# A change to a kernel

A Trainium2 kernel in raw Bass. Each change is traced through the code before it is run; then its result is given, and at the end why.

## The inputs

From the reference program:

~~~python
kernel_name = 'mk_adj_ffn_d1_adj_r2_e4d03a'
~~~

The reference program's inputs, by name, type and shape:

~~~text
x: float32 [16, 512, 256]
adj: float32 [16, 512, 512]
L0_gnn_W1: float32 [512, 256]
L0_gnn_b1: float32 [512]
L0_gnn_gamma: float32 [512]
L0_gnn_beta: float32 [512]
L0_gnn_W2: float32 [256, 512]
L0_gnn_b2: float32 [256]
L0_ffn_weight: float32 [256, 256]
~~~

## The kernel

This version passes the check below. Parts that the changes do not touch are left out, as marked.

~~~python
import concourse.bass as bass
from concourse import mybir
from concourse.alu_op_type import AluOpType as ALU
from contextlib import ExitStack
def adjacency_gnn_then_fp8_ffn(nc, x, adj, W1, b1, gamma, beta, W2, b2, ffn_w, out):
    FP32, FP16, BF16, U32 = mybir.dt.float32, mybir.dt.float16, mybir.dt.bfloat16, mybir.dt.uint32
    ACT = mybir.ActivationFunctionType
    AX = mybir.AxisListType
    PART = 128
    G, C, D = x.shape
    F = W1.shape[0]
    TILES, DT, FT = C // PART, D // PART, F // PART
# ... lines 13 to 33 left out
    U_STRIDE = D + 2
# ... lines 35 to 38 left out
    with ExitStack() as ctx:
# ... lines 40 to 45 left out
        def small(*shape):
            size = 1
            for s in shape:
                size *= s
            at, taken[0] = taken[0], taken[0] + size
            part = rows[:, at:at + size]
            return part if len(shape) == 1 else part.rearrange("p (a b) -> p a b", b=shape[1])
        x1 = sb("x1", [PART, G, TILES, D], FP32)
        v = sb("v", [PART, G, TILES, D], FP32)
        w1_hi = sb("w1_hi", [PART, DT, F], FP16)
        w1_lo = sb("w1_lo", [PART, DT, F], FP16)
        w2_hi = sb("w2_hi", [PART, FT, D], FP16)
        w2_lo = sb("w2_lo", [PART, FT, D], FP16)
        wq = sb("wq", [PART, DT, D], BF16)
        b1_all = sb("b1_all", [PART, F], FP32)
        b2_all = sb("b2_all", [PART, D], FP32)
        beta_w2 = sb("beta_w2", [PART, D], FP32)
        ident = sb("ident", [PART, PART], FP32)
        edge_w = sb("edge_w", [PART, TILES, G, W_PAD], BF16)
        H = [sb(f"H{s}", [PART, TILES, C], FP16) for s in range(SLOTS)]
        HT = [sb(f"HT{s}", [PART, TILES, TILES, PART], FP16) for s in range(SLOTS)]
        u = sb("u", [PART, TILES, D], FP32)
        u_hi = sb("u_hi", [PART, TILES, U_STRIDE], FP16)
        u_lo = sb("u_lo", [PART, TILES, D], FP16)
        m_hi = sb("m_hi", [PART, TILES, D], FP16)
        m_lo = sb("m_lo", [PART, TILES, D], FP16)
        z_hi = sb("z_hi", [PART, DT, C], FP16)
        z_lo = sb("z_lo", [PART, DT, C], FP16)
        h = sb("h", [PART, TILES, F], FP32)
        r_parts = sb("r_parts", [PART, 2, TILES, F], FP16)
# ... lines 76 to 88 stand in the diff
        dinv_first, dinv1, dinv2 = small(TILES), small(TILES), [small(TILES) for p in range(2)]
        row_bound, h_scale, scale_sq, eps_row = small(TILES), small(TILES), small(TILES), small(TILES)
        h_sum, h_neg_mean, h_sq, h_var, h_rstd = small(TILES), small(TILES), small(TILES), small(TILES), small(TILES)
        v_six, v_mv = small(TILES, 6), small(TILES, 2)
        v_var, v_rstd, v_neg_mean, v_shift = small(TILES), small(TILES), small(TILES), small(TILES)
        v_amax = small(G + 1)
        w_amax, w_amax_all, w_safe, w_pow2, w_inv, w_mul = small(4), small(4), small(4), small(4), small(4), small(4)
        dinv_mul, bias_mul, bias_col, bias_floor = small(2), small(1), small(DT), small(2)
        w2_sum, w2_neg_mean = small(DT), small(DT)
        ffn_scale = small(12)
        early_v = v[:, G - 8:G - 2, :, :].rearrange("p g k d -> p (g k d)")
        w1_raw = early_v[:, 0:1024].rearrange("p (k d) -> p k d", k=FT)
        w2_raw = early_v[:, 1024:2048].rearrange("p (k f) -> p k f", k=DT)
        gamma_row, beta_row = early_v[:, 2048:2560], early_v[:, 2560:3072]
        edge_rows = early_v[:, 3072:3584]
        edge_cols, edge_rest, edge_rest2 = (early_v[:, 3584 + 64 * i:3648 + 64 * i].rearrange("p (k g) -> p k g", k=TILES) for i in range(3))
        ffn_raw, wq_in, wq_rounder, wq_sum = (early_v[:, 3776 + 512 * i:4288 + 512 * i] for i in range(4))
        early_x = x1[:, G - 4:G, :, :].rearrange("p g k d -> p (g k d)")
        w1T_raw = early_x[:, 0:1024].rearrange("p (k f) -> p k f", k=DT)
        w2T_raw = early_x[:, 1024:2048].rearrange("p (k d) -> p k d", k=FT)
        w2g = early_x[:, 2048:3072].rearrange("p (k f) -> p k f", k=DT)
# ... lines 110 to 114 left out
        psum = ctx.enter_context(nc.psum_tensor("banks", [PART, 8, 512], FP32))
        bank = [psum[:, i, :] for i in range(8)]
# ... lines 117 to 121 left out
        def p_bank(n, j):
            return bank[roles(n)[0][j]]
        def d_bank(n):
            return bank[roles(n)[1]]
        def z_bank(n, k):
            return bank[roles(n)[2][k]]
        def xw_bank(n, q):
            p, d, z, w = roles(n)
            return bank[(w, p[0])[q]]
        def a_bank(n, t):
            p, d, z, w = roles(n)
            return bank[(p[1], p[2], p[3], z[0])[t]]
        def p2_bank(n, j):
            p, d, z, w = roles(n)
            return bank[(z[1], w, p[0], d)[j]]
        o_bank = a_bank
        edge_bank, amax_bank = bank[7], bank[7]
        w1T_banks = [bank[5], bank[6]]
# ... lines 140 to 145 stand in the diff
        x_in = [sem(f"x_in{i}") for i in range(4)]
        adj_fetched = sem("adj_fetched")
        HT_in = [sem(f"HT_in{s}") for s in range(SLOTS)]
        rT_hi_in = [sem(f"rT_hi_in{t}") for t in range(TILES)]
        rT_lo_in = [sem(f"rT_lo_in{t}") for t in range(TILES)]
        w1_in, w2_in, gamma_in, beta_in, b1_in, b2_in, ffn_in, edge_in = (
            sem("w1_in"), sem("w2_in"), sem("gamma_in"), sem("beta_in"), sem("b1_in"), sem("b2_in"), sem("ffn_in"), sem("edge_in"))
        ident_zero, ident_done, consts_done = sem("ident_zero"), sem("ident_done"), sem("consts_done")
        edge_rows_zero, edge_rows_T, edge_copied, edge_w_done, setup_vec = (
            sem("edge_rows_zero"), sem("edge_rows_T"), sem("edge_copied"), sem("edge_w_done"), sem("setup_vec"))
        w1_T, w1T_copied, w1_hi_done, w1_done = sem("w1_T"), sem("w1T_copied"), sem("w1_hi_done"), sem("w1_done")
        w2g_done, w2b_done, w2_sum_done, w2_mean_done, w2c_done, bias_col_done = (
            sem("w2g_done"), sem("w2b_done"), sem("w2_sum_done"), sem("w2_mean_done"), sem("w2c_done"), sem("bias_col_done"))
        amax_rows, amax_T, w2_amax_rows, w2_amax_T, scales_done, bias_floor_done = (
            sem("amax_rows"), sem("amax_T"), sem("w2_amax_rows"), sem("w2_amax_T"), sem("scales_done"), sem("bias_floor_done"))
# ... lines 161 to 163 left out
        u_done, u_hi_done, u_lo_done, base_half, base_done = (
            sem("u_done"), sem("u_hi_done"), sem("u_lo_done"), sem("base_half"), sem("base_done"))
# ... lines 166 to 173 left out
        a_psum, a_done, relu_done, r_hi_done, r_lo_done = (
            sem("a_psum"), sem("a_done"), sem("relu_done"), sem("r_hi_done"), sem("r_lo_done"))
        mean_done, sq_done, h_var_done, h_rstd_done = sem("mean_done"), sem("sq_done"), sem("h_var_done"), sem("h_rstd_done")
# ... lines 177 to 184 left out
        block = ctx.enter_context(nc.Block())
        def wait(eng, semaphore, count):
            if count > 0:
# ... lines 188 to 193 stand in the diff
                wait(sp, x_in[g % 4], 16 * (g // 4))
                sp.dma_start(x1[:, g, :, :], x_dram[g]).then_inc(x_in[g % 4], 16)
            def fetch_adj(g):
                wait(sp, H_done, g)
                sp.dma_start(adj_in, adj_dram[g]).then_inc(adj_fetched, 16)
            def transpose_mask(g):
                sp.wait_ge(H_done, g + 1)
                wait(sp, o_psum, TILES * (g - 2))
                sp.dma_start_transpose(HT[g % SLOTS][:, :, :, :].rearrange("p a b c -> p (a b) c"),
                                       H[g % SLOTS][:, :, :].rearrange("p a b -> p (a b)")).then_inc(HT_in[g % SLOTS], 16)
            def transpose_r_hi(g, t):
                sp.wait_ge(r_hi_done, TILES * g + t + 1)
                if t % 2 == 0:
                    wait(sp, xw_lo_done, PAIRS * (g - 1) + t // 2 + 1)
                sp.dma_start_transpose(rT_hi[:, t, :, :], r_hi[:, t, :]).then_inc(rT_hi_in[t], 16)
            def transpose_r_lo(g, t):
                sp.wait_ge(r_lo_done, TILES * g + t + 1)
                if t == 0:
                    wait(sp, p2_psum, TILES * g)
                sp.dma_start_transpose(rT_lo[:, t, :, :], r_lo[:, t, :]).then_inc(rT_lo_in[t], 16)
# ... lines 214 to 232 stand in the diff
                        transpose_r_lo(n, t)
            for n in range(G):
                step(n)
            for g in range(G):
                sp.wait_ge(y_done, g + 1)
                sp.dma_start(out_dram[g], x1[:, g, :, :]).then_inc(out_stored, 16)
            sp.wait_ge(out_stored, 16 * G)
        @block.gpsimd
        def _(pool):
            nc.gpsimd.memset(ident[:, :], 0.0).then_inc(ident_zero, 1)
            pool.wait_ge(ident_zero, 1)
            nc.gpsimd.affine_select(out=ident[:, :], in_=ident[:, :], compare_op=ALU.not_equal, fill=1.0, base=0,
                                    pattern=[[-1, PART]], channel_multiplier=1).then_inc(ident_done, 1)
# ... lines 246 to 249 left out
            nc.gpsimd.memset(u_hi[:, :, D:U_STRIDE], 1.0).then_inc(consts_done, 1)
            pool.wait_ge(consts_done, 5)
            def x_inverse_std(g):
                pool.wait_ge(x_moments, g + 1)
                nc.gpsimd.tensor_tensor(x_var[:, :], x_mv[:, :, 1], eps_col[:, :], ALU.add).then_inc(x_var_done, 1)
                pool.wait_ge(x_var_done, g + 1)
                nc.gpsimd.tensor_tensor(x_rstd[:, :], x_var[:, :], minus_half[:, :], ALU.pow).then_inc(x_rstd_done, 1)
# ... lines 257 to 269 stand in the diff
                    pool.wait_ge(bias_floor_done, 1)
                nc.gpsimd.tensor_scalar(row_bound[:, :], dinv1[:, :], ROW_BOUND, bias_floor[:, 1:2], ALU.mult, ALU.max).then_inc(row_bound_done, 1)
                pool.wait_ge(row_bound_done, g + 1)
# ... lines 273 to 278 left out
            def h_inverse_std(g):
                pool.wait_ge(sq_done, TILES * (g + 1))
                pool.wait_ge(eps_row_done, g + 1)
                nc.gpsimd.tensor_tensor(h_var[:, :], h_sq[:, :], eps_row[:, :], ALU.add).then_inc(h_var_done, 1)
                pool.wait_ge(h_var_done, g + 1)
                nc.gpsimd.tensor_tensor(h_rstd[:, :], h_var[:, :], minus_half[:, :], ALU.pow).then_inc(h_rstd_done, 1)
            def v_inverse_std(g):
                pool.wait_ge(v_moments, g + 1)
                nc.gpsimd.tensor_tensor(v_var[:, :], v_mv[:, :, 1], eps_col[:, :], ALU.add).then_inc(v_var_done, 1)
                nc.gpsimd.tensor_scalar(v_neg_mean[:, :], v_mv[:, :, 0], -1.0, 0.0, ALU.mult, ALU.add).then_inc(v_var_done, 1)
# ... lines 289 to 292 left out
            def xw_low(g, q):
                pool.wait_ge(xw_hi_done, PAIRS * g + q + 1)
                nc.gpsimd.tensor_tensor(xw_lo[q], xw[q], xw_hi[q], ALU.subtract).then_inc(xw_lo_done, 1)
            def r_low(g, t):
                pool.wait_ge(r_hi_done, TILES * g + t + 1)
                nc.gpsimd.tensor_tensor(r_lo[:, t, :], h[:, t, :], r_hi[:, t, :], ALU.subtract).then_inc(r_lo_done, 1)
            x_inverse_std(0)
            u_low(0)
# ... lines 301 to 317 stand in the diff
                    xw_low(n - 1, 0)
                    xw_low(n - 1, 1)
                if live(n):
                    r_low(n, 0)
                if live(n + 1):
                    u_low(n + 1)
# ... lines 324 to 330 stand in the diff
            for n in range(G):
                pool.wait_ge(q_sum_done, n + 1)
                wait(pool, y_psum, n - 1)
                for k in range(DT):
                    part = slice(C * k, C * (k + 1))
                    nc.gpsimd.tensor_tensor(qT[n % 2][:, k, :], q_sum[n % 2][:, part], q_rounder[n % 2][:, part], ALU.subtract).then_inc(q_done, 1)
        @block.scalar
# ... lines 338 to 352 stand in the diff
            def square(g, t):
                act.wait_ge(mean_done, g + 1)
                nc.scalar.activation(squares[t], h[:, t, :], ACT.Square, bias=h_neg_mean[:, t:t + 1],
                                     accum_out=h_sq[:, t:t + 1]).then_inc(sq_done, 1)
            def z_high(n, k):
                act.wait_ge(z_psum, DT * n + k + 1)
                nc.scalar.activation(z_hi[:, k, :], z_bank(n, k)[:, :], ACT.Copy, scale=Z_DOWN).then_inc(z_hi_done, 1)
            def normalise_v(g, t):
                act.wait_ge(v_shift_done, g + 1)
                nc.scalar.activation(v[:, g, t, :], x1[:, g, t, :], ACT.Identity,
                                     bias=v_shift[:, t:t + 1], scale=v_rstd[:, t:t + 1]).then_inc(v_done, 1)
            def xw_high(g, q):
                act.wait_ge(xw_done, TILES * g + 2 * q + 2)
                nc.scalar.activation(xw_hi[q], xw[q], ACT.Copy).then_inc(xw_hi_done, 1)
            def relu(n, t):
                act.wait_ge(h_scale_done, n + 1)
                act.wait_ge(a_done, TILES * n + t + 1)
                nc.scalar.activation(h[:, t, :], h[:, t, :], ACT.Relu, scale=h_scale[:, t:t + 1],
                                     accum_out=h_sum[:, t:t + 1]).then_inc(relu_done, 1)
            def r_high(n, t):
                act.wait_ge(relu_done, TILES * n + t + 1)
                nc.scalar.activation(r_hi[:, t, :], h[:, t, :], ACT.Copy).then_inc(r_hi_done, 1)
            def m2_high(n, j):
                act.wait_ge(p2_psum, TILES * (n - 1) + j + 1)
                nc.scalar.activation(m_hi[:, j, :], p2_bank(n, j)[:, 0:D], ACT.Copy, scale=binv[(n - 1) % 2][:, j:j + 1]).then_inc(m2_hi_done, 1)
            def negative_mean(n):
                act.wait_ge(relu_done, TILES * (n + 1))
                nc.scalar.activation(h_neg_mean[:, :], h_sum[:, :], ACT.Copy, scale=-1.0 / F).then_inc(mean_done, 1)
            u_high(0)
            for k in range(DT):
                act.wait_ge(w1_T, k + 1)
                nc.scalar.activation(w1T_raw[:, k, :], w1T_banks[k], ACT.Copy).then_inc(w1T_copied, 1)
            def split_w1():
# ... lines 386 to 395 stand in the diff
                for o in range(DT):
                    nc.scalar.activation(w2g[:, o, :], w2g[:, o, :], ACT.Identity, bias=w2_neg_mean[:, o:o + 1]).then_inc(w2c_done, 1)
            def bias_through_w2():
# ... lines 399 to 426 stand in the diff
                if live(n - 1):
                    xw_high(n - 1, 0)
                if live(n - 2):
                    normalise_v(n - 2, 2)
                    normalise_v(n - 2, 3)
                if live(n - 1):
                    xw_high(n - 1, 1)
# ... lines 434 to 439 stand in the diff
                    relu(n, 1)
                    r_high(n, 1)
# ... lines 442 to 450 left out
                    m2_high(n, 2)
                    m2_high(n, 3)
# ... lines 453 to 463 stand in the diff
            for n in range(G):
                act.wait_ge(vT_psum, n + 1)
                wait(act, q_rounder_done, n - 1)
# ... lines 467 to 469 left out
        def _(dve):
            chain = [0]
            def link(ins):
                chain[0] += 1
                ins.then_inc(setup_vec, 1)
                dve.wait_ge(setup_vec, chain[0])
            nc.vector.memset(edge_rows, 0.0).then_inc(edge_rows_zero, 1)
            nc.vector.memset(edge_w[:, :, :, :], 0.0).then_inc(edge_rows_zero, 1)
            def x_stats(g, t):
                if t == 0:
                    dve.wait_ge(x_in[g % 4], 16 * (g // 4 + 1))
                    nc.vector.memset(dve_gate[:, 0:1], 0.0)
                nc.vector.bn_stats(x_six[:, t, :], x1[:, g, t, :]).then_inc(x_six_done, 1)
            def x_aggregate(g):
                dve.wait_ge(x_six_done, TILES * (g + 1))
                nc.vector.memset(dve_gate[:, 1:2], 0.0)
                for t in range(TILES):
                    ins = nc.vector.bn_aggr(x_mv[:, t, :], x_six[:, t, :])
                ins.then_inc(x_moments, 1)
            def x_statistics(g):
                for t in range(TILES):
                    x_stats(g, t)
# ... lines 492 to 500 stand in the diff
                wait(dve, p2_psum, TILES * (g - 2))
                nc.vector.tensor_scalar(H[g % SLOTS][:, :, :], adj_in, 0.0, None, ALU.not_equal).then_inc(H_done, 1)
            def invert_count(n, j):
                dve.wait_ge(p_psum, TILES * n + j + 1)
                nc.vector.tensor_scalar(count64[:, j:j + 1], p_bank(n, j)[:, D:D + 1], 1.0, 1.0 / M_SCALE, ALU.max, ALU.mult).then_inc(count_done, 1)
                dve.wait_ge(count_done, TILES * n + j + 1)
                nc.vector.reciprocal(binv64[:, j:j + 1], count64[:, j:j + 1]).then_inc(binv64_done, 1)
            def m_low(n, j):
                dve.wait_ge(m_hi_done, TILES * n + j + 1)
                nc.vector.scalar_tensor_tensor(m_lo[:, j, :], p_bank(n, j)[:, 0:D], binv64[:, j:j + 1], m_hi[:, j, :],
                                               ALU.mult, ALU.subtract).then_inc(m_lo_done, 1)
# ... lines 512 to 514 left out
            def degrees(n):
                sums, deg, dinv = (d_bank(n)[:, a:b] for a, b in ((0, 16), (16, 20), (20, 24)))
                dve.wait_ge(d_psum, n + 1)
                nc.vector.tensor_reduce(deg, sums.rearrange("p (k c) -> p k c", c=W_PAD), AX.X, ALU.add).then_inc(deg_steps, 1)
# ... lines 519 to 529 left out
            def v_stats(g, t):
                if t == 0:
                    dve.wait_ge(x1_done, TILES * (g + 1))
                    nc.vector.memset(dve_gate[:, 2:3], 0.0)
                nc.vector.bn_stats(v_six[:, t, :], x1[:, g, t, :]).then_inc(v_six_done, 1)
            def v_aggregate(g):
                dve.wait_ge(v_six_done, TILES * (g + 1))
                nc.vector.memset(dve_gate[:, 3:4], 0.0)
# ... lines 538 to 540 left out
            def z_low(n, k):
                dve.wait_ge(z_hi_done, DT * n + k + 1)
                nc.vector.scalar_tensor_tensor(z_lo[:, k, :], z_bank(n, k)[:, :], Z_DOWN, z_hi[:, k, :],
                                               ALU.mult, ALU.subtract).then_inc(z_lo_done, 1)
            def scale_xw(n, q):
# ... lines 546 to 549 left out
                for tt in range(2):
                    t = 2 * q + tt
                    nc.vector.scalar_tensor_tensor(xw[q][:, D * tt:D * (tt + 1)], xw_bank(n, q)[:, D * tt:D * (tt + 1)], h_rstd[:, t:t + 1],
                                                   beta_w2[:, :], ALU.mult, ALU.add).then_inc(xw_done, 1)
            def make_h(n, t):
                dve.wait_ge(dinv1_done, n + 1)
                dve.wait_ge(a_psum, TILES * n + t + 1)
                nc.vector.scalar_tensor_tensor(h[:, t, :], a_bank(n, t)[:, :], dinv1[:, t:t + 1], b1_all[:, :],
                                               ALU.mult, ALU.add).then_inc(a_done, 1)
            def m2_low(n, j):
                dve.wait_ge(m2_hi_done, TILES * (n - 1) + j + 1)
                nc.vector.scalar_tensor_tensor(m_lo[:, j, :], p2_bank(n, j)[:, 0:D], binv[(n - 1) % 2][:, j:j + 1], m_hi[:, j, :],
                                               ALU.mult, ALU.subtract).then_inc(m2_lo_done, 1)
            def largest_v(g, at, tiles):
                dve.wait_ge(v_done, TILES * g + tiles.stop)
                nc.vector.tensor_reduce(v_amax[:, at:at + 1], v[:, g, tiles, :], AX.XY, ALU.max,
                                        apply_absolute_value=True).then_inc(v_amax_done, 1)
            def add_o(n, t):
                dve.wait_ge(base_done, n)
                dve.wait_ge(dinv2_done, n)
# ... lines 570 to 580 stand in the diff
            def edge_weights():
                dve.wait_ge(edge_rows_T, 1)
                edge_psum = edge_bank.rearrange("p (k c) -> p k c", k=TILES)[:, :, 0:G]
# ... lines 584 to 587 left out
                link(nc.vector.tensor_tensor(edge_rest, edge_cols, edge_w[:, :, :, 0], ALU.subtract))
                nc.vector.tensor_copy(edge_w[:, :, :, 1], edge_rest).then_inc(edge_w_done, 1)
                dve.wait_ge(edge_w_done, 2)
                link(nc.vector.tensor_tensor(edge_rest2, edge_rest, edge_w[:, :, :, 1], ALU.subtract))
                nc.vector.tensor_copy(edge_w[:, :, :, 2], edge_rest2).then_inc(edge_w_done, 1)
# ... lines 593 to 599 stand in the diff
                nc.vector.tensor_scalar(w_mul[:, 0:1], w_inv[:, 0:1], W_SCALE, None, ALU.mult).then_inc(scales_done, 1)
                link(nc.vector.tensor_scalar(dinv_mul[:, 0:1], w_pow2[:, 0:1], 1.0 / (Z_SCALE * W_SCALE), None, ALU.mult))
            def finish_w1():
                for k in range(DT):
                    dve.wait_ge(w1_hi_done, k + 1)
                    nc.vector.scalar_tensor_tensor(w1_lo[:, k, :], w1T_raw[:, k, :], w_mul[:, 0:1], w1_hi[:, k, :],
                                                   ALU.mult, ALU.subtract).then_inc(w1_done, 1)
# ... lines 607 to 618 stand in the diff
                nc.vector.tensor_scalar(w_mul[:, 1:2], w_inv[:, 1:2], W_SCALE, None, ALU.mult).then_inc(scales_done, 1)
                link(nc.vector.tensor_scalar(bias_mul[:, :], w_inv[:, 1:2], X_SCALE, None, ALU.mult))
                link(nc.vector.tensor_scalar(dinv_mul[:, 1:2], w_pow2[:, 1:2], 1.0 / X_SCALE, None, ALU.mult))
                nc.vector.tensor_scalar(dinv2[0][:, :], dinv_first[:, :], dinv_mul[:, 1:2], None, ALU.mult).then_inc(dinv2_done, 1)
                nc.vector.tensor_scalar(beta_w2[:, :], bias_bank, bias_mul[:, :], None, ALU.mult).then_inc(beta_w2_done, 1)
            def finish_w2():
                dve.wait_ge(w2_hi_done, 1)
                nc.vector.scalar_tensor_tensor(w2_lo[:, :, :], w2T_raw, w_mul[:, 1:2], w2_hi[:, :, :],
                                               ALU.mult, ALU.subtract).then_inc(w2_done, 1)
            def round_ffn_weight(part):
                if part == 0:
                    link(nc.vector.tensor_scalar(w_safe[:, 3:4], w_amax_all[:, 3:4], AMAX_FLOOR, None, ALU.max))
                    link(nc.vector.reciprocal(w_inv[:, 3:4], w_safe[:, 3:4]))
                    link(nc.vector.tensor_scalar(w_mul[:, 3:4], w_inv[:, 3:4], FP8_MAX, None, ALU.mult))
                    link(nc.vector.reciprocal(ffn_scale[:, 6:7], w_mul[:, 3:4]))
                if part == 1:
                    link(nc.vector.tensor_scalar(wq_in, ffn_raw, w_mul[:, 3:4], None, ALU.mult))
                if part == 2:
                    link(nc.vector.scalar_tensor_tensor(wq_rounder, wq_in, -1.0, wq_in, ALU.mult, ALU.max))
                if part == 3:
                    link(nc.vector.tensor_scalar(wq_rounder, wq_rounder, ROUND_FLOOR, ROUND_SCALE, ALU.max, ALU.mult))
                if part == 4:
                    link(nc.vector.tensor_tensor(wq_sum, wq_in, wq_rounder, ALU.add))
                if part == 5:
                    link(nc.vector.tensor_tensor(wq[:, :, :].rearrange("p k d -> p (k d)"), wq_sum, wq_rounder, ALU.subtract))
# ... lines 644 to 653 stand in the diff
                    invert_count(n, 1)
                    m_low(n, 0)
# ... lines 656 to 658 left out
                    m_low(n, 2)
                    m_low(n, 3)
# ... lines 661 to 667 stand in the diff
                    v_stats(n - 2, 0)
# ... lines 669 to 705 stand in the diff
                    for q in range(PAIRS):
                        largest_v(n - 2, n - 2 + q, slice(2 * q, 2 * q + 2))
                elif live(n - 2):
# ... lines 709 to 712 left out
            for n in range(G + 2):
                step(n)
            dve.wait_ge(v_amax_done, G + 1)
            nc.vector.tensor_reduce(ffn_scale[:, 0:1], v_amax[:, :], AX.X, ALU.max).then_inc(row_amax_done, 1)
            dve.wait_ge(row_amax_T, 1)
            link(nc.vector.tensor_reduce(ffn_scale[:, 1:2], ffn_amax_bank[:, 0:PART], AX.X, ALU.max))
            link(nc.vector.tensor_scalar(ffn_scale[:, 2:3], ffn_scale[:, 1:2], AMAX_FLOOR, None, ALU.max))
            link(nc.vector.reciprocal(ffn_scale[:, 3:4], ffn_scale[:, 2:3]))
# ... lines 721 to 723 left out
            link(nc.vector.reciprocal(ffn_scale[:, 5:6], ffn_scale[:, 4:5]))
            link(nc.vector.tensor_tensor(ffn_scale[:, 7:8], ffn_scale[:, 5:6], ffn_scale[:, 6:7], ALU.mult))
            def ffn_step(n):
                par = n % 2
                if live(n):
                    dve.wait_ge(q_abs_done, n + 1)
                    wait(dve, q_done, DT * (n - 1))
                    nc.vector.tensor_scalar(q_rounder[par], q_abs[par], ROUND_FLOOR * ROUND_UP, None, ALU.max).then_inc(q_rounder_done, 1)
                    dve.wait_ge(q_rounder_done, n + 1)
                    nc.vector.scalar_tensor_tensor(q_sum[par], vT_banks[par].rearrange("p k c -> p (k c)"), ffn_scale[:, 4:5],
                                                   q_rounder[par], ALU.mult, ALU.add).then_inc(q_sum_done, 1)
                if live(n - 2):
                    dve.wait_ge(y_psum, n - 1)
                    row = x1[:, n - 2, :, :].rearrange("p k d -> p (k d)")
                    nc.vector.scalar_tensor_tensor(row, y_banks[par].rearrange("p b c -> p (b c)"), ffn_scale[:, 7:8], row,
                                                   ALU.mult, ALU.add).then_inc(y_done, 1)
            for n in range(G + 2):
                ffn_step(n)
        @block.tensor
        def _(pe):
            def on_all_partitions(dst, column):
                return nc.tensor.transpose(dst, column.to_broadcast([PART, PART]), ident[:, :])
            def edge_sums(n, j, parts, last=True):
                mask, dst = H[n % SLOTS], p_bank(n, j)
                for k in range(TILES):
                    for part in parts:
                        low = part == "lo"
                        cols = D if low else D + 1
                        moving = u_lo[:, k, :] if low else u_hi[:, k, 0:D + 1]
# ... lines 753 to 756 left out
            def transpose_w1():
                pe.wait_ge(w1_in, 16)
                for k in range(DT):
                    for f in range(FT):
# ... lines 761 to 781 stand in the diff
                    pe.wait_ge(edge_w_done, 3)
                if n == 1:
                    pe.wait_ge(beta_w2_done, 1)
                wait(pe, x1_done, TILES * (n - 2) + 1)
# ... lines 786 to 790 left out
            def node_sums(n, d):
                wait(pe, x1_done, TILES * (n - 2) + d + 2)
                if n == 0:
                    pe.wait_ge(w1T_copied, d + 1)
# ... lines 795 to 803 left out
            def through_w2(n, q):
                g = n - 1
                wait(pe, x1_done, TILES * (n - 1))
# ... lines 807 to 809 left out
                for tt in range(2):
# ... lines 811 to 813 left out
                    dst = xw_bank(n, q)[:, D * tt:D * (tt + 1)]
# ... lines 815 to 826 left out
            def edge_sums2(n, j):
                mask = H[(n - 1) % SLOTS]
                for k in range(TILES):
                    pe.wait_ge(xw_lo_done, PAIRS * (n - 1) + k // 2 + 1)
                    hi, lo = (part[k // 2][:, D * (k % 2):D * (k % 2 + 1)] for part in (xw_hi, xw_lo))
                    nc.tensor.matmul(p2_bank(n, j)[:, 0:D], mask[:, k, PART * j:PART * (j + 1)], hi, start=(k == 0), stop=False)
                    ins = nc.tensor.matmul(p2_bank(n, j)[:, 0:D], mask[:, k, PART * j:PART * (j + 1)], lo,
                                           start=False, stop=(k == TILES - 1))
                ins.then_inc(p2_psum, 1)
            def outputs(n):
                for k in range(TILES):
                    pe.wait_ge(m2_lo_done, TILES * (n - 1) + k + 1)
                    for t in range(TILES):
                        if k == 0 and live(n):
                            pe.wait_ge(a_done, TILES * n + t + 1)
                        stationary = HT[(n - 1) % SLOTS][:, t, k, :]
                        nc.tensor.matmul(o_bank(n, t)[:, 0:D], stationary, m_hi[:, k, :], start=(k == 0), stop=False)
                        ins = nc.tensor.matmul(o_bank(n, t)[:, 0:D], stationary, m_lo[:, k, :], start=False, stop=(k == TILES - 1))
# ... lines 845 to 852 stand in the diff
                    ins = nc.tensor.matmul(bias_bank[:, PART * o:PART * (o + 1)], bias_col[:, o:o + 1].to_broadcast([PART, PART]),
                                           ident[:, :], start=True, stop=True)
                ins.then_inc(w2_amax_T, 1)
                for q in range(PAIRS):
                    pe.wait_ge(a_done, 3 + q)
                    for kk in range(2):
                        for o in range(DT):
                            f = 2 * q + kk
                            ins = nc.tensor.transpose(w2T_banks[q][:, D * kk + PART * o:D * kk + PART * (o + 1)],
                                                      w2g[:, o, PART * f:PART * (f + 1)], ident[:, :])
                    ins.then_inc(w2_T, 1)
            pe.wait_ge(ident_done, 1)
            pe.wait_ge(edge_in, 16)
            for k in range(TILES):
                ins = nc.tensor.transpose(edge_bank[:, PART * k:PART * (k + 1)], edge_rows[:, PART * k:PART * (k + 1)], ident[:, :])
            ins.then_inc(edge_rows_T, 1)
            def step(n):
                if n == 0:
                    first_edge_sums()
                elif live(n):
                    pe.wait_ge(H_done, n + 1)
                    pe.wait_ge(u_lo_done, n + 1)
# ... lines 875 to 897 left out
            for n in range(G + 1):
                step(n)
            def transpose_v(g):
                wait(pe, q_sum_done, g - 1)
                for k in range(DT):
                    for t in range(TILES):
                        ins = nc.tensor.transpose(vT_banks[g % 2][:, k, PART * t:PART * (t + 1)], v[:, g, t, PART * k:PART * (k + 1)], ident[:, :])
                ins.then_inc(vT_psum, 1)
            def product(g):
                pe.wait_ge(q_done, DT * (g + 1))
                wait(pe, y_done, g - 1)
# ... lines 909 to 913 left out
            pe.wait_ge(x1_done, TILES * G)
# ... lines 915 to 918 left out
            on_all_partitions(ffn_amax_bank[:, 0:PART], ffn_scale[:, 0:1]).then_inc(row_amax_T, 1)
# ... lines 920 to 941 left out
~~~

## The check

Each version is built for the chip and then run in the instruction-level simulator with its race detector on. The run must end, and the outputs must be finite and agree with the reference within bounds. A version can fail by a data race, a semaphore race, a deadlock, NaN or inf, wrong values, a read of memory that it has not written, or a refusal by the build. The simulator fills memory that was never written with NaN and refuses most reads of bytes that still belong to an earlier tile.

## Change 1, to the kernel above

~~~diff
--- before.py
+++ after.py
@@ -76,13 +76,14 @@
         r_hi, r_lo = r_parts[:, 0, :, :], r_parts[:, 1, :, :]
         rT_hi = sb("rT_hi", [PART, TILES, FT, PART], FP16)
         rT_lo = sb("rT_lo", [PART, TILES, FT, PART], FP16)
+        u_first = v[:, 0, :, :]
         adj_in = v[:, G - 2:G, :, :].rearrange("p g k d -> p (g k d)").rearrange("p (k e) -> p k e", k=TILES)
         squares = [part[:, k, :].bitcast(BF16) for part in (z_hi, z_lo) for k in range(DT)]
         xw = [rT_hi[:, 2 * q:2 * q + 2, :, :].rearrange("p t k c -> p (t k c)").bitcast(FP32) for q in range(PAIRS)]
         xw_hi, xw_lo = ([rT_lo[:, 2 * q + part, :, :].rearrange("p k c -> p (k c)") for q in range(PAIRS)] for part in range(2))
         minus_half, minus_one = small(TILES), small(TILES)
         eps_col, eps_f = small(TILES), small(TILES)
-        pool_gate, dve_gate = small(TILES), small(8)
+        act_gate, dve_gate = small(TILES), small(8)
         x_six, x_mv, x_var, x_rstd = small(TILES, 6), small(TILES, 2), small(TILES), small(TILES)
         count64, binv64, binv = small(TILES), small(TILES), [small(TILES) for p in range(2)]
         deg_safe, deg_inv = small(TILES), small(TILES)
@@ -140,6 +141,7 @@
         w2T_banks = [bank[3], bank[5]]
         w2_amax_bank = bank[1]
         bias_bank = bank[1][:, 2 * PART:4 * PART]
+        ffn_amax_early_bank = bank[2]
         vT_banks = [psum[:, 4 + 2 * p:6 + 2 * p, :] for p in range(2)]
         y_banks = [psum[:, 2 * p:2 * p + 2, :] for p in range(2)]
         ffn_amax_bank = bank[0]
@@ -188,6 +190,8 @@
                 eng.wait_ge(semaphore, count)
         def live(g):
             return 0 <= g < G
+        def u_of(g):
+            return u_first if g == 0 else u[:, :, :]
         @block.sync
         def _(sp):
             def fetch_x(g):
@@ -214,19 +218,30 @@
             fetch_x(0)
             fetch_adj(0)
             sp.dma_start(w1_raw, W1.rearrange("(k p) d -> p k d", p=PART)).then_inc(w1_in, 16)
+            transpose_mask(0)
             sp.dma_start(w2_raw, W2.rearrange("(k p) f -> p k f", p=PART)).then_inc(w2_in, 16)
+            sp.dma_start(gamma_row, gamma.partition_broadcast(PART)).then_inc(gamma_in, 16)
+            sp.dma_start(beta_row, beta.partition_broadcast(PART)).then_inc(beta_in, 16)
             fetch_x(1)
-            transpose_mask(0)
+            sp.dma_start(b1_all[:, :], b1.partition_broadcast(PART)).then_inc(b1_in, 16)
             fetch_adj(1)
+            sp.dma_start(ffn_raw.rearrange("p (k d) -> p k d", k=DT), ffn_w.rearrange("(k p) d -> p k d", p=PART)).then_inc(ffn_in, 16)
+            sp.dma_start(b2_all[:, :], b2.partition_broadcast(PART)).then_inc(b2_in, 16)
             fetch_x(2)
+            def transpose_r(g, t):
+                transpose_r_hi(g, t)
+                transpose_r_lo(g, t)
             def step(n):
                 if live(n + 1):
                     transpose_mask(n + 1)
+                if n == 0:
+                    for t in range(TILES):
+                        transpose_r(n, t)
                 if live(n + 2):
                     fetch_adj(n + 2)
                 if live(n + 3):
                     fetch_x(n + 3)
-                if live(n):
+                if 0 < n < G:
                     for t in range(TILES):
                         transpose_r_hi(n, t)
                     for t in range(TILES):
@@ -257,13 +272,13 @@
             def u_low(g):
                 pool.wait_ge(u_hi_done, g + 1)
                 wait(pool, p_psum, TILES * g)
-                nc.gpsimd.tensor_tensor(u_lo[:, :, :], u[:, :, :], u_hi[:, :, 0:D], ALU.subtract).then_inc(u_lo_done, 1)
+                nc.gpsimd.tensor_tensor(u_lo[:, :, :], u_of(g), u_hi[:, :, 0:D], ALU.subtract).then_inc(u_lo_done, 1)
             def make_base(g):
                 if g == 0:
                     pool.wait_ge(b2_in, 16)
-                nc.gpsimd.tensor_tensor(u[:, :, :], u[:, :, :], b2_all[:, :].unsqueeze(1).to_broadcast([PART, TILES, D]), ALU.add).then_inc(base_half, 1)
+                nc.gpsimd.tensor_tensor(u_of(g), u_of(g), b2_all[:, :].unsqueeze(1).to_broadcast([PART, TILES, D]), ALU.add).then_inc(base_half, 1)
                 pool.wait_ge(base_half, g + 1)
-                nc.gpsimd.tensor_tensor(x1[:, g, :, :], x1[:, g, :, :], u[:, :, :], ALU.add).then_inc(base_done, 1)
+                nc.gpsimd.tensor_tensor(x1[:, g, :, :], x1[:, g, :, :], u_of(g), ALU.add).then_inc(base_done, 1)
             def row_scale(g):
                 pool.wait_ge(dinv1_done, g + 1)
                 if g == 0:
@@ -301,17 +316,23 @@
             pool.wait_ge(w2_in, 16)
             pool.wait_ge(gamma_in, 16)
             nc.gpsimd.tensor_tensor(w2g, w2_raw, gamma_row.unsqueeze(1).to_broadcast([PART, DT, F]), ALU.mult).then_inc(w2g_done, 1)
-            x_inverse_std(1)
             pool.wait_ge(beta_in, 16)
             nc.gpsimd.tensor_tensor(w2b, w2_raw, beta_row.unsqueeze(1).to_broadcast([PART, DT, F]), ALU.mult).then_inc(w2b_done, 1)
             def step(n):
-                if live(n):
+                if 1 < n < G:
                     make_base(n)
+                if n == 0:
+                    x_inverse_std(1)
+                if live(n):
                     row_scale(n)
+                if n == 1:
+                    x_inverse_std(2)
                 if live(n - 1):
                     h_inverse_std(n - 1)
                 if live(n):
                     row_eps(n)
+                if n == 1:
+                    make_base(n)
                 if live(n - 2):
                     v_inverse_std(n - 2)
                 if live(n - 1):
@@ -324,7 +345,9 @@
                 if live(n):
                     for t in (1, 2, 3):
                         r_low(n, t)
-                if live(n + 2):
+                if n == 0:
+                    make_base(n)
+                elif live(n + 2):
                     x_inverse_std(n + 2)
             for n in range(G + 2):
                 step(n)
@@ -338,15 +361,12 @@
         def _(act):
             act.wait_ge(edge_rows_zero, 1)
             act.dma_start(edge_rows[0:G, :], edge_w_dram).then_inc(edge_in, 16)
-            act.dma_start(b1_all[:, :], b1.partition_broadcast(PART)).then_inc(b1_in, 16)
-            act.dma_start(gamma_row, gamma.partition_broadcast(PART)).then_inc(gamma_in, 16)
-            act.dma_start(beta_row, beta.partition_broadcast(PART)).then_inc(beta_in, 16)
-            act.dma_start(b2_all[:, :], b2.partition_broadcast(PART)).then_inc(b2_in, 16)
-            act.dma_start(ffn_raw.rearrange("p (k d) -> p k d", k=DT), ffn_w.rearrange("(k p) d -> p k d", p=PART)).then_inc(ffn_in, 16)
+            act.wait_ge(ident_done, 1)
+            nc.scalar.activation(act_gate[:, 0:1], ident[:, 0:1], ACT.Copy)
             def u_high(g):
                 act.wait_ge(u_done, TILES * (g + 1))
                 wait(act, p_psum, TILES * g)
-                nc.scalar.activation(u_hi[:, :, 0:D], u[:, :, :], ACT.Copy).then_inc(u_hi_done, 1)
+                nc.scalar.activation(u_hi[:, :, 0:D], u_of(g), ACT.Copy).then_inc(u_hi_done, 1)
             def m_high(n, j):
                 act.wait_ge(binv64_done, TILES * n + j + 1)
                 nc.scalar.activation(m_hi[:, j, :], p_bank(n, j)[:, 0:D], ACT.Copy, scale=binv64[:, j:j + 1]).then_inc(m_hi_done, 1)
@@ -386,10 +406,10 @@
                 act.wait_ge(scales_done, 1)
                 for k in range(DT):
                     nc.scalar.activation(w1_hi[:, k, :], w1T_raw[:, k, :], ACT.Copy, scale=w_mul[:, 0:1]).then_inc(w1_hi_done, 1)
+            def sum_w2(o):
+                act.wait_ge(w2g_done, 1)
+                nc.scalar.activation(w2g[:, o, :], w2g[:, o, :], ACT.Copy, accum_out=w2_sum[:, o:o + 1]).then_inc(w2_sum_done, 1)
             def centre_w2():
-                act.wait_ge(w2g_done, 1)
-                for o in range(DT):
-                    nc.scalar.activation(w2g[:, o, :], w2g[:, o, :], ACT.Copy, accum_out=w2_sum[:, o:o + 1]).then_inc(w2_sum_done, 1)
                 act.wait_ge(w2_sum_done, DT)
                 nc.scalar.activation(w2_neg_mean[:, :], w2_sum[:, :], ACT.Copy, scale=-1.0 / F).then_inc(w2_mean_done, 1)
                 act.wait_ge(w2_mean_done, 1)
@@ -399,28 +419,35 @@
                 act.wait_ge(w2b_done, 1)
                 for o in range(DT):
                     nc.scalar.activation(w2b[:, o, :], w2b[:, o, :], ACT.Copy, accum_out=bias_col[:, o:o + 1]).then_inc(bias_col_done, 1)
-            def split_w2():
+            def evict_w2():
                 for q in range(PAIRS):
                     act.wait_ge(w2_T, q + 1)
                     nc.scalar.activation(w2T_raw[:, 2 * q:2 * q + 2, :].rearrange("p k d -> p (k d)"), w2T_banks[q], ACT.Copy).then_inc(w2T_copied, 1)
+            def split_w2():
                 act.wait_ge(w2T_copied, PAIRS)
                 act.wait_ge(scales_done, 2)
                 nc.scalar.activation(w2_hi[:, :, :], w2T_raw, ACT.Copy, scale=w_mul[:, 1:2]).then_inc(w2_hi_done, 1)
+            split_w1()
             def step(n):
                 if live(n):
                     for j in range(TILES):
                         m_high(n, j)
+                if n == 1:
+                    split_w2()
+                    negative_mean(0)
+                    square(0, 0)
+                    square(0, 1)
                 if live(n - 1):
                     square(n - 1, 2)
                     square(n - 1, 3)
-                if n == 0:
-                    split_w1()
                 if live(n):
                     z_high(n, 0)
+                    if n == 0:
+                        sum_w2(0)
                     z_high(n, 1)
                 if n == 0:
+                    sum_w2(1)
                     centre_w2()
-                    bias_through_w2()
                 if live(n - 2):
                     normalise_v(n - 2, 0)
                     normalise_v(n - 2, 1)
@@ -434,6 +461,8 @@
                 if live(n):
                     relu(n, 0)
                     r_high(n, 0)
+                if n == 0:
+                    bias_through_w2()
                 if live(n + 1):
                     u_high(n + 1)
                 if live(n):
@@ -453,11 +482,12 @@
                 if live(n):
                     relu(n, 3)
                     r_high(n, 3)
+                if n == 0:
+                    evict_w2()
+                elif live(n):
                     negative_mean(n)
                     square(n, 0)
                     square(n, 1)
-                if n == 0:
-                    split_w2()
             for n in range(G + 2):
                 step(n)
             act.wait_ge(ffn_scales_done, 1)
@@ -492,9 +522,10 @@
                 x_aggregate(g)
             def make_u(g):
                 dve.wait_ge(x_rstd_done, g + 1)
-                wait(dve, base_done, g)
+                if g > 1:
+                    dve.wait_ge(base_done, g)
                 for t in range(TILES):
-                    nc.vector.tensor_scalar(u[:, t, :], x1[:, g, t, :], x_mv[:, t, 0:1], x_rstd[:, t:t + 1],
+                    nc.vector.tensor_scalar(u_of(g)[:, t, :], x1[:, g, t, :], x_mv[:, t, 0:1], x_rstd[:, t:t + 1],
                                             ALU.subtract, ALU.mult).then_inc(u_done, 1)
             def make_mask(g):
                 dve.wait_ge(adj_fetched, 16 * (g + 1))
@@ -570,11 +601,10 @@
                 dve.wait_ge(o_psum, TILES * (n - 1) + t + 1)
                 nc.vector.scalar_tensor_tensor(x1[:, n - 1, t, :], o_bank(n, t)[:, 0:D], dinv2[(n - 1) % 2][:, t:t + 1], x1[:, n - 1, t, :],
                                                ALU.mult, ALU.add).then_inc(x1_done, 1)
-            def row_magnitudes():
+            def w1_magnitude():
                 dve.wait_ge(w1_in, 16)
                 nc.vector.tensor_reduce(w_amax[:, 0:1], w1_raw, AX.XY, ALU.max, apply_absolute_value=True).then_inc(amax_rows, 1)
-                dve.wait_ge(ffn_in, 16)
-                nc.vector.tensor_reduce(w_amax[:, 3:4], ffn_raw, AX.X, ALU.max, apply_absolute_value=True).then_inc(amax_rows, 1)
+            def b1_magnitude():
                 dve.wait_ge(b1_in, 16)
                 link(nc.vector.tensor_reduce(bias_floor[:, 0:1], b1_all[:, :], AX.X, ALU.max, apply_absolute_value=True))
                 nc.vector.tensor_scalar(bias_floor[:, 1:2], bias_floor[:, 0:1], BIAS_BOUND, BOUND_FLOOR, ALU.mult, ALU.max).then_inc(bias_floor_done, 1)
@@ -593,7 +623,6 @@
             def scale_w1():
                 dve.wait_ge(amax_T, 1)
                 link(nc.vector.tensor_reduce(w_amax_all[:, 0:1], amax_bank[:, 0:PART], AX.X, ALU.max))
-                link(nc.vector.tensor_reduce(w_amax_all[:, 3:4], amax_bank[:, PART:2 * PART], AX.X, ALU.max))
                 link(nc.vector.tensor_scalar(w_safe[:, 0:1], w_amax_all[:, 0:1], WEIGHT_FLOOR, None, ALU.max))
                 link(nc.vector.tensor_scalar(w_pow2[:, 0:1].bitcast(U32), w_safe[:, 0:1].bitcast(U32), EXPONENT, None, ALU.bitwise_and))
                 link(nc.vector.reciprocal(w_inv[:, 0:1], w_pow2[:, 0:1]))
@@ -607,12 +636,15 @@
             def w2_magnitudes():
                 dve.wait_ge(w2c_done, DT)
                 nc.vector.tensor_reduce(w_amax[:, 1:2], w2g, AX.XY, ALU.max, apply_absolute_value=True).then_inc(w2_amax_rows, 1)
+                dve.wait_ge(ffn_in, 16)
+                nc.vector.tensor_reduce(w_amax[:, 3:4], ffn_raw, AX.X, ALU.max, apply_absolute_value=True).then_inc(w2_amax_rows, 1)
                 dve.wait_ge(bias_col_done, DT)
                 link(nc.vector.tensor_reduce(w_amax[:, 2:3], bias_col[:, :], AX.X, ALU.max, apply_absolute_value=True))
                 nc.vector.tensor_scalar(w_amax[:, 2:3], w_amax[:, 2:3], 1.0 / F, None, ALU.mult).then_inc(w2_amax_rows, 1)
             def scale_w2():
                 dve.wait_ge(w2_amax_T, 1)
                 link(nc.vector.tensor_reduce(w_amax_all[:, 1:2], w2_amax_bank[:, 0:2 * PART], AX.X, ALU.max))
+                link(nc.vector.tensor_reduce(w_amax_all[:, 3:4], ffn_amax_early_bank[:, 0:PART], AX.X, ALU.max))
                 link(nc.vector.tensor_scalar(w_safe[:, 1:2], w_amax_all[:, 1:2], WEIGHT_FLOOR, None, ALU.max))
                 link(nc.vector.tensor_scalar(w_pow2[:, 1:2].bitcast(U32), w_safe[:, 1:2].bitcast(U32), EXPONENT, None, ALU.bitwise_and))
                 link(nc.vector.reciprocal(w_inv[:, 1:2], w_pow2[:, 1:2]))
@@ -644,10 +676,10 @@
             x_statistics(0)
             make_u(0)
             make_mask(0)
-            row_magnitudes()
             edge_weights()
+            w1_magnitude()
             scale_w1()
-            x_statistics(1)
+            finish_w1()
             def step(n):
                 if live(n):
                     invert_count(n, 0)
@@ -661,7 +693,8 @@
                     degrees(n)
                     keep_binv(n)
                 if n == 0:
-                    finish_w1()
+                    for t in range(TILES - 1):
+                        x_stats(1, t)
                 if n == 1:
                     finish_w2()
                 if live(n - 2):
@@ -669,37 +702,47 @@
                     v_stats(n - 2, 1)
                 if live(n):
                     z_low(n, 0)
+                if n == 0:
+                    x_stats(1, TILES - 1)
                 if live(n - 2):
                     v_stats(n - 2, 2)
                     v_stats(n - 2, 3)
                     v_aggregate(n - 2)
                 if live(n):
                     z_low(n, 1)
+                if n == 0:
+                    x_aggregate(1)
+                    b1_magnitude()
+                if n == 1:
+                    x_statistics(2)
                 if live(n - 1):
                     scale_xw(n, 0)
                 if live(n + 1):
                     make_mask(n + 1)
+                if n == 0:
+                    make_u(n + 1)
                 if live(n - 1):
                     scale_xw(n, 1)
                 if live(n):
                     make_h(n, 0)
-                if live(n + 1):
+                if 0 < n < G - 1:
                     make_u(n + 1)
                 if live(n):
                     make_h(n, 1)
                     make_h(n, 2)
+                if n == 0:
+                    w2_magnitudes()
+                if live(n):
                     make_h(n, 3)
-                if n == 0:
-                    w2_magnitudes()
                 for j in range(TILES):
                     if live(n - 1):
                         m2_low(n, j)
-                    if live(n + 2):
+                    if n > 0 and live(n + 2):
                         x_stats(n + 2, j)
-                if live(n + 2):
+                if n == 0:
+                    scale_w2()
+                elif live(n + 2):
                     x_aggregate(n + 2)
-                if n == 0:
-                    scale_w2()
                 if 2 <= n < 8:
                     round_ffn_weight(n - 2)
                 if n == G + 1:
@@ -761,21 +804,21 @@
                         ins = nc.tensor.transpose(w1T_banks[k][:, PART * f:PART * (f + 1)], w1_raw[:, f, PART * k:PART * (k + 1)], ident[:, :])
                     ins.then_inc(w1_T, 1)
             def first_maxima():
-                pe.wait_ge(amax_rows, 2)
+                pe.wait_ge(amax_rows, 1)
                 pe.wait_ge(edge_copied, 1)
-                on_all_partitions(amax_bank[:, 0:PART], w_amax[:, 0:1])
-                on_all_partitions(amax_bank[:, PART:2 * PART], w_amax[:, 3:4]).then_inc(amax_T, 1)
+                on_all_partitions(amax_bank[:, 0:PART], w_amax[:, 0:1]).then_inc(amax_T, 1)
             def first_edge_sums():
+                transpose_w1()
                 pe.wait_ge(consts_done, 5)
                 pe.wait_ge(H_done, 1)
                 pe.wait_ge(u_hi_done, 1)
                 for j in range(TILES):
                     edge_sums(0, j, ("hi",), last=False)
-                transpose_w1()
+                    if j == 2:
+                        first_maxima()
                 pe.wait_ge(u_lo_done, 1)
                 for j in range(TILES):
                     edge_sums(0, j, ("lo",))
-                first_maxima()
             def degree_sums(n):
                 pe.wait_ge(HT_in[n % SLOTS], 16 * (n // SLOTS + 1))
                 if n == 0:
@@ -845,8 +888,9 @@
                         if k == TILES - 1:
                             ins.then_inc(o_psum, 1)
             def prepare_w2():
-                pe.wait_ge(w2_amax_rows, 2)
-                pe.wait_ge(a_done, 1)
+                pe.wait_ge(w2_amax_rows, 3)
+                pe.wait_ge(a_done, 2)
+                on_all_partitions(ffn_amax_early_bank[:, 0:PART], w_amax[:, 3:4])
                 on_all_partitions(w2_amax_bank[:, 0:PART], w_amax[:, 1:2])
                 on_all_partitions(w2_amax_bank[:, PART:2 * PART], w_amax[:, 2:3])
                 for o in range(DT):
~~~

### Trace

1. Hunks in order.
- Adds `u_first = v[:, 0, :, :]`; `pool_gate` becomes `act_gate`.
- Adds `ffn_amax_early_bank = bank[2]` and `u_of(g)`.
- SP: `transpose_mask(0)` moves up, five loads arrive from ACT, and step 0 interleaves hi/lo r transposes before `fetch_adj(2)`.
- Pool: `u_of` in `u_low` and `make_base`; `make_base(0)`, `make_base(1)`, `x_inverse_std(1)` and `x_inverse_std(2)` are moved.
- ACT: a gate activation; `sum_w2`, `evict_w2` and `split_w2` separated; `split_w1` before the steps; `negative_mean(0)` and `square(0,0..1)` move to step 1.
- DVE: the base wait applies only for g > 1; magnitudes are split; `finish_w1`, statistics, `make_u` and `w2_magnitudes` are moved.
- PE: `transpose_w1` first, `first_maxima` after j=2, and `prepare_w2` adds a transpose to bank 2.

2. Sizes. `edge_cols` is 64 columns split by k=TILES. TILES is 4 (six parts of `early_v` hold ends up to 5824, so TILES*D = 1024 with D = 256), giving G = 16. `early_v` is v[8:14], `adj_in` v[14:16], and `early_x` x1[12:16]. Does `u_first` (v[0]) meet any of them? None reaches group 0. `normalise_v(0, t)` writes v[0] later: it waits on `v_shift_done`, behind `v_moments`, behind `x1_done`, and `add_o(1, t)` begins `dve.wait_ge(base_done, n)` with n = 1. The last use of `u_first`, in `make_base(0)`, is therefore finished.

3. `u` without the wait at g = 1. `make_u(1)` is the first writer of `u`, since group 0 lives in v[0]; nothing earlier reads it. `make_u(2)` waits `base_done` ≥ 2, and Pool issues `make_base(0)` at the end of step 0 and `make_base(1)` in step 1, so 2 means group 1. `make_base(1)` modifies `u` in place: `u_low(1)` ran in Pool's step 0 behind `u_hi_done` ≥ 2, so ACT's reader has finished, and the `base_half` ≥ 1 wait in `make_base(0)`, behind `u_low(1)` on Pool, covers the other. For g = 0, `u_low(0)` waits `u_hi_done` ≥ 1 before any base. A middle trip, n = 5: Pool makes base 5 and DVE's `make_u(6)` waits 6. `0 < n < G - 1` ends with n = 14, making group 15.

4. x statistics order. DVE aggregates 0 in setup, 1 in step 0, 2 early in step 1, 3 at the end of step 1, then n+2. Pool runs `x_inverse_std` 0; 1 at n=0; 2 and 3 at n=1; then n+2. The counts match. Can Pool overwrite `x_rstd` under `make_u(1)`? It waits `x_moments` ≥ 3, issued by DVE after `make_u(1)`, and the Trainium skill gives VectorE's queue as strict FIFO. Does `x_aggregate(2)` overwrite `x_mv` under Pool's read for group 1? `make_u(1)` already waited `x_rstd_done` ≥ 2, which follows that read.

5. Start-up deadlock. SP's `transpose_mask(0)` waits `H_done` 1 with only x0, adj0 and w1 issued. DVE reaches `make_mask(0)` through `x_statistics(0)` and `make_u(0)`, needing x and Pool constants; no moved load is required. PE transposes w1 on `w1_in`, then needs `H_done` and `u_hi_done`. `first_maxima` waits `amax_rows` 1 and `edge_copied` 1; DVE runs `edge_weights` then `w1_magnitude`, neither needing edge sums. `scale_w1` waits `amax_T`, given after j = 2. ACT copies w1T and enters `split_w1` on `scales_done` 1; then `finish_w1`. The chain is acyclic.

6. Is bank 7 or 5/6 one of p_bank(0, j)? `roles` is left out. The earlier order wrote w1T in 5 and 6 between hi and lo sums of the same accumulations, and amax in 7 before those were read, so a p bank there would have destroyed sums. The moved transposes touch the same banks. Bank 7's edge data is protected by `edge_copied`.

7. Step 0, DVE against ACT and Pool. After `z_low(0,1)`, DVE runs `x_aggregate(1)`, then `b1_magnitude`. Pool: `x_inverse_std(1)` needs `x_moments` 2, then `row_scale(0)` needs `bias_floor_done`; both are issued before DVE's `make_u(1)` and `make_h`. ACT's `sum_w2(0)` needs `w2g_done`, issued by Pool before its steps. `relu(0,0)` needs `a_done` 1, then `bias_through_w2`. DVE's `w2_magnitudes` stands after `make_h(0,2)` and needs `bias_col_done`; ACT reaches that needing only `make_h(0,0)`. Then `make_h(0,3)`, `relu(0,3)`, `evict_w2`. No cycle.

8. `prepare_w2`. `w2_amax_rows` receives w2, ffn and bias increments, three; PE waits 3. Bank 2: which data was there? The waits `a_done` 1 for bank 1, `3 + q` for banks 3 and 5 fit a_bank(0, ·) = banks 1, 2, 3, 5, so bank 2 is a_bank(0,1) and `pe.wait_ge(a_done, 2)` frees it. The next user: `degree_sums` and `node_sums` waits on x1_done point to d in bank 1 and z in 2 and 3 at n = 1. `pe.wait_ge(beta_w2_done, 1)` at n == 1 precedes; DVE reads `ffn_amax_early_bank` before computing `beta_w2`. The mapping is inferred since `roles` is unseen. Completion: `w2_amax_T` sits on a later matmul, and the Trainium skill says MATMULs complete in program order.

9. Does bank 3 survive `evict_w2`? ACT evicts before `m_high(1, ·)`; node sums of group 1 need m_lo behind those, so reuse is ordered. `split_w2` in step 1 waits `scales_done` 2, raised at DVE's end of step 0. `finish_w2` on DVE comes after `m_low(1,3)`, and ACT's split follows all four `m_high(1)`; it cannot block itself.

10. Squares alias z_hi and z_lo. `square(0,0)` now writes z_hi in step 1, ahead of `z_high(1,0)` on ACT, and PE's readers of z_hi for group 0 finished before `a_psum`, behind `relu_done`. h is overwritten by `make_h(1,0)` only after `a_psum` of group 1, which needs `z_high(1, ·)`, behind the squares. `negative_mean(0)` is issued once: step 0 takes `evict_w2`, and n ≥ 1 takes the `elif`.

11. Step 1 Pool. `x_inverse_std(2)` blocks `h_inverse_std(0)` until DVE passes `z_low(1,1)`; that needs ACT's squares and `z_high`, not Pool's h_rstd. DVE's `scale_xw(1, 0)` comes after `x_statistics(2)`. `make_u(2)` waits for `make_base(1)`, which needs `sq_done` 4 and dinv1 only. `row_eps` is left out; in Pool order nothing printed ties it to a later DVE step.

12. SP step 0: `transpose_r(0, t)` needs r_lo of all t before `fetch_adj(2)` and `fetch_x(3)`. DVE asks for adj 2 and x 3 only in step 1; r_lo(0,3) needs `make_h(0,3)`, free of both. All transposes stay on the SP queue, so the skill's warning about two transposing streams is met. ffn_w and b2 loads are issued before these.

13. Operands. `act_gate[:, 0:1]` is written after `ident_done`; ident is initialised by then. `u_of(g)[:, t, :]` has u's shape in SBUF, legal on DVE, ACT and Pool. `w_amax_all[:, 3:4]` is written in `scale_w2` before round part 0 at n = 2. Whether a left-out line still names `pool_gate` cannot be seen; no printed line does.

14. Weighing: no fault found. The riskiest new access is the ffn maximum in bank 2, closed by `pe.wait_ge(a_done, 2)` before and `beta_w2_done` after; next is v[0] as u, closed by `base_done`. The forecast is a pass, with residual risk in the unseen `roles` and row lines.

Verdict before the run: it passes the check (chance of passing: 88 in 100).

### Result

The version failed with a data race.

~~~text
RaceCondition: Single-core race (core 0)
READ(x1) without proper synchronization with prior op WRITE(x1) which is Activation instruction #4, but this READ is only synchronized with Activation instructions through #3.
Prior Instruction I-1259 : ACT Activation wait:S[w1_T]>=1 out=[dt.float32@x1_set+12288:[[16384, 128], [1, 512]]] in=[dt.float32@banks_set+2560:[[4096, 128], [1, 512]], 0, 1, 0] func=ActivationFunctionType.Copy  update:S[w1T_copied]++1
Current Instruction I-1263 : ACT Activation wait:S[scales_done]>=1 out=[dt.float16@w1_hi_set:[[1024, 128], [1, 512]]] in=[dt.float32@x1_set+12288:[[16384, 128], [1, 512]], 0, dt.float32@rows_set+229:[[280, 128], [1, 1]], 0] func=ActivationFunctionType.Copy  update:S[w1_hi_done]++1
~~~

## Trying a fix

The prior write, `I-1259`, is the ACT copy of `w1T_banks[0]` into `w1T_raw`, which lies inside `x1`; it raises `w1T_copied` by 1. The current read, `I-1263`, is the first activation of `split_w1`, and waits only for `scales_done` ≥ 1. That count comes from `w1_magnitude`, `first_maxima` and `scale_w1`, none of which waits for the copies. ACT is therefore synchronized only through its instruction #3, while the copy is #4. Program order on ACT does not by itself make the written bytes visible. The change's `split_w1()` before `def step(n)` set this off: four `m_high` calls with their waits used to stand between. The repair must count both copies, DT in all, before the first read. `split_w1` is the place: `split_w2` already waits so on `w2T_copied`, and `centre_w2` on `w2_sum_done`.

~~~diff
--- before.py
+++ after.py
@@ -404,4 +404,5 @@
                 nc.scalar.activation(w1T_raw[:, k, :], w1T_banks[k], ACT.Copy).then_inc(w1T_copied, 1)
             def split_w1():
+                act.wait_ge(w1T_copied, DT)
                 act.wait_ge(scales_done, 1)
                 for k in range(DT):
~~~

Each of the DT copies adds one to `w1T_copied`, so the wait for DT holds `split_w1` until both halves are written. The copies are issued earlier on ACT and need only `w1_T`, so no cycle arises, and nothing else is printed that raises this semaphore. The remaining risk is a second fault: `square(0, 0)` now writes `z_hi` shortly before `z_high(1, 0)` overwrites it, and bank 2 rests on the left-out `roles`. Chance of passing: 77 in 100.

The patched version failed with a data race.

~~~text
RaceCondition: Single-core race (core 0)
WRITE(z_hi) without proper synchronization with prior op WRITE(z_hi) which is Activation instruction #38, but this WRITE is only synchronized with Activation instructions through #37.
Prior Instruction I-1331 : ACT Activation wait:S[mean_done]>=1 out=[dt.bfloat16@z_hi_set:[[1024, 128], [1, 512]], dt.float32@rows_set+132:[[280, 128], [1, 1]]] in=[dt.float32@h_set:[[2048, 128], [1, 512]], dt.float32@rows_set+128:[[280, 128], [1, 1]], 1, 0] func=ActivationFunctionType.Square  update:S[sq_done]++1
Current Instruction I-1339 : ACT Activation wait:S[z_psum]>=3 out=[dt.float16@z_hi_set:[[1024, 128], [1, 512]]] in=[dt.float32@banks_set+1024:[[4096, 128], [1, 512]], 0, 0.0625, 0] func=ActivationFunctionType.Copy  update:S[z_hi_done]++1
~~~

### A second try, on top of the first

The first fault is gone: the run now gets past `split_w1`, and another race that it hid shows. `I-1331` is `square(0, 0)`, ACT instruction #38, which writes `z_hi` through `squares[0]`; `I-1339` is `z_high(1, 0)`, which overwrites the same bytes after `z_psum` ≥ 3. ACT is synchronized only through #37, which `mean_done` ≥ 1 covers. Before the change, `square(0, 0)` and `square(0, 1)` preceded the `m_high(1, j)` calls, so a `z_psum` count that rested on those calls came after the squares too. The change moved both squares behind `m_high(1, j)`, which ends that proof, and trace step 10 counted ACT's order as enough. `square(0, 1)` and `z_high(1, 1)` share the slip in the other half of `z_hi`. A wait for both `sq_done` increments, after the two squares, closes both.

~~~diff
--- before.py
+++ after.py
@@ -439,4 +439,5 @@
                     square(0, 0)
                     square(0, 1)
+                    act.wait_ge(sq_done, 2)
                 if live(n - 1):
                     square(n - 1, 2)
~~~

Two increments of `sq_done` are the two squares that write `z_hi`, so both `z_high(1, k)` overwrites follow completed writes. The squares are issued before the wait and need only `mean_done`, so it cannot block itself; later increments come from squares after the wait on ACT. Squares 2 and 3 write `z_lo`, which DVE overwrites after `z_hi_done`, raised by later ACT instructions. What remains is a further hidden race, above all in bank 2 or a left-out line. Chance of passing: 82 in 100.

The patched version passed the check.

The pass confirms that both waits order the flagged accesses, which cures both races in the simulator; the patched version was not run on a chip. The first wait alone removed the first race; the second ran only with it. Waiting for DT holds the k = 0 split for the k = 1 copy too, which that split does not read; the first try's "must count both copies" is stricter than needed, since a wait for k + 1 inside the loop would order each pair. That `z_psum` rested on `m_high` is likely, its PE lines being left out.

## Why change 1 failed

For these two ACT pairs the detector asks for an explicit drain or a wait descending from the earlier writer's increment or that of a later compute instruction on its queue, for a read and an overwrite alike. Before the change the copies were likely covered by `m_low(0, 0)` on `m_hi_done`, carried back by `binv64_done`; the squares likely by `m_high(1, j)`. Chip harm is unclear: the Trainium skill's page "VectorE: DVE Perf Modes" measured stale same-engine reads, cured by one intervening DVE op, and each pair has an ACT instruction between.

The trace in hindsight. Step 5 left a gap behind a true sentence: "ACT copies w1T and enters `split_w1` on `scales_done` 1". It tested the chain for deadlock only, and never asked what makes the copy complete before the read of `w1T_raw`. In the printed lines of the failing version, `w1T_copied` is waited on by PE's `node_sums`, never by ACT.

Step 10 repeats the gap. It placed `square(0,0)` "ahead of `z_high(1,0)` on ACT" and let that close the overwrite, though `squares[0]` and `squares[1]` are z_hi itself and no printed line makes `z_psum` follow `sq_done`. The second run reported this pair; the patched version adds `act.wait_ge(sq_done, 2)` there and no longer has that fault.

Step 14 ranked bank 2 and v[0] as the riskiest accesses and overlooked both ACT pairs, so its forecast of a pass was wrong.

Step 11 has a smaller slip: `make_base(1)` does not need "`sq_done` 4 and dinv1 only", because `x_inverse_std(2)` stands before it on Pool and waits for `x_moments` ≥ 3. DVE runs `x_statistics(2)` before `make_u(2)`, so that wait makes no cycle.

To carry over. When a change moves an instruction on ACT, DVE or Pool nearer to an earlier writer of its bytes on the same engine's queue, as on ACT here, or moves away the instructions whose waits proved that writer complete, find an explicit drain between them or a wait that descends from the writer's own increment or that of a later compute instruction on that queue, for read-after-write and write-after-write alike; queue order there does not satisfy the checker.
